# A change to a kernel

A Trainium2 kernel in raw Bass. Each change is traced through the code before it is run; then its result is given, and at the end why.

## The inputs

From the reference program:

~~~python
kernel_name = 'mk_xattn_ffn_d2_seqx_r8_960f4d'
~~~

The reference program's inputs, by name, type and shape:

~~~text
x: float32 [16, 128, 128]
ctx_1024: float32 [16, 77, 128]
L0_xattn_Wq: float32 [128, 128]
L0_xattn_bq: float32 [128]
L0_xattn_Wk: float32 [128, 128]
L0_xattn_bk: float32 [128]
L0_xattn_Wv: float32 [128, 128]
L0_xattn_bv: float32 [128]
L0_xattn_Wo: float32 [128, 128]
L0_xattn_bo: float32 [128]
L0_ffn_wqkv: float32 [2, 128, 1536]
L0_ffn_q_scale: float32 [2, 64]
L0_ffn_k_scale: float32 [2, 64]
L0_ffn_wo: float32 [2, 512, 128]
L0_ffn_ln_g: float32 [2, 128]
L0_ffn_ln_b: float32 [2, 128]
L0_ffn_w1: float32 [2, 128, 682]
L0_ffn_b1: float32 [2, 682]
L0_ffn_w2: float32 [2, 341, 128]
L0_ffn_b2: float32 [2, 128]
L1_xattn_Wq_c: float32 [128, 128]
L1_xattn_bq_c: float32 [128]
L1_xattn_Wk_s: float32 [128, 128]
L1_xattn_bk_s: float32 [128]
L1_xattn_Wv_s: float32 [128, 128]
L1_xattn_bv_s: float32 [128]
L1_xattn_Wq_s: float32 [128, 128]
L1_xattn_bq_s: float32 [128]
L1_xattn_Wk_c: float32 [128, 128]
L1_xattn_bk_c: float32 [128]
L1_xattn_Wv_c: float32 [128, 128]
L1_xattn_bv_c: float32 [128]
L1_xattn_Wg: float32 [128, 256]
L1_xattn_bg: float32 [128]
L1_ffn_w1: float32 [512, 128]
L1_ffn_conv_w: float32 [512, 1, 3]
L1_ffn_conv_b: float32 [512]
L1_ffn_w2: float32 [128, 512]
~~~

## The kernel

This version passes the check below. Parts that the changes do not touch are left out, as marked.

~~~python
from contextlib import ExitStack
import numpy as np
import concourse.bass as bass
from concourse import mybir
F32 = mybir.dt.float32
BF16 = mybir.dt.bfloat16
ALU = mybir.AluOpType
ACT = mybir.ActivationFunctionType
AX = mybir.AxisListType
B, T, D, S = 16, 128, 128, 77
NB = 4
NG = B // NB
LAYERS, HEADS, DH = 2, 8, 64
HALF = HEADS // 2
INNER = HEADS * DH
HID = 341
HT = (128, 128, HID - 256)
DHID = 512
TOPK = int(2 * np.log(T))
MAGIC = 1.5 * 2.0 ** 23
NEG = -1.0e30
LN_EPS = 1e-5
CORR_SCALE = 1.0 / np.sqrt(D)
NBANKS = 8
CONST_COLS = {}
def constant_array():
# ... lines 27 to 32 left out
    dft = np.concatenate([cosines, sines], axis=1)
# ... lines 34 to 58 left out
    at = 0
# ... lines 60 to 64 left out
CONST_WIDTH = max(b for _, b in CONST_COLS.values())
WEIGHTS = {"corr_w": 4 * 128, "corr_bv": 1, "lngb": 2 * LAYERS, "b1": LAYERS * 6, "cb": 7,
# ... lines 67 to 73 left out
def weight_array(i):
# ... lines 75 to 83 left out
    for l in range(LAYERS):
        for j, rows in enumerate(HT):
            for part in range(2):
                at = part * HID + 128 * j
# ... lines 88 to 94 left out
    cross = ("q_c", "k_s", "v_s", "q_s", "k_c", "v_c", "g")
# ... lines 96 to 109 left out
    def __init__(self, sem, per_group, step=1):
        self.sem, self.per_group, self.step = sem, per_group * step, step
# ... lines 112 to 116 left out
class Chain(Signal):
    def __init__(self, sem, per_group):
        super().__init__(sem, per_group)
        self.n = 0
    def link(self, eng, g, ins):
        self.n += 1
        self.raised_by(ins)
        self.wait(eng, g, self.n)
ATTN_BANKS, FF_BANKS, FINISH_BANKS = 4, 2, 2
PAIRS = NB // 2
# ... lines 127 to 142 left out
        part, _, step = word.rpartition(":")
        name, *numbers = step.split(".")
        yield (part or "attn", name, *(int(n) for n in numbers))
def psum_units(part):
# ... lines 147 to 163 left out
    if part == "ff":
        last = [u for u in units if u[1:3] == (LAYERS - 1, PAIRS - 1)]
# ... lines 166 to 170 left out
class Banks:
    def __init__(self, order, tensors, filled, freed):
        self.tensors, self.filled, self.freed = tensors, filled, freed
        self.at = {name: n for n, name in enumerate(order)}
# ... lines 175 to 185 left out
    def fills(self, name, ins):
        ins.then_inc(self.filled[self.at[name] % self.nbanks], 1)
# ... lines 188 to 193 left out
    def frees(self, name, ins):
        ins.then_inc(self.freed[self.at[name] % self.nbanks], 1)
def xattn_ffn_stack_kernel(nc, x, ctx_in, ctxT_in, consts, weights, rows_in, out):
    stack = ExitStack()
    with stack:
        def sb(name, shape, dt=F32):
            return stack.enter_context(nc.sbuf_tensor(name, shape, dt))
        def sem(name):
            return stack.enter_context(nc.semaphore(name))
        cst = sb("cst", [128, CONST_WIDTH])
        def const(name, rows=128):
            a, b = CONST_COLS[name]
            return cst[0:rows, a:b]
        ident = const("ident")
        ident_b = sb("ident_b", [128, 128], BF16)
        mask_b = sb("mask_b", [128, HALF, 128], BF16)
        ones = sb("ones", [128, 128])
        first = WEIGHT_AT["q2"][1]
        late = sb("late_weights", [128, sum(WEIGHTS.values()) - first])
# ... lines 213 to 216 left out
        corr_w = weight("corr_w").rearrange("p (n o) -> p n o", n=4)
        corr_bv = weight("corr_bv")
        lngb = weight("lngb").rearrange("p (a l) -> p a l", a=2)
        b1 = weight("b1").rearrange("p (l a j) -> p l a j", l=LAYERS, a=2)
        cb = weight("cb")
        cw = weight("cw").rearrange("p (n o) -> p n o", n=8)
        wqkv = weight("wqkv").rearrange("p (l f) -> p l f", l=LAYERS)
        wo = weight("wo").rearrange("p (l a d) -> p l a d", l=LAYERS, a=4)
        w2 = weight("w2").rearrange("p (l a d) -> p l a d", l=LAYERS, a=3)
        corr_rows = sb("corr_rows", [1, 2, 128])
        bv_cols = sb("bv_cols", [128, S])
        wvo = sb("wvo", [128, 128])
        bvo = sb("bvo", [S, 128])
        bias_f = sb("bias_f", [128, 2, 128])
        scales = sb("scales", [128, 2, LAYERS, DH])
        rope = sb("rope", [128, LAYERS, 2, 2, DH])
        w1g = sb("w1g", [128, LAYERS, 2 * HID])
        cbs = sb("cbs", [128, 3])
        qsum = sb("qsum", [128, 2])
        qscale = sb("qscale", [128, 6])
        conv_parts = sb("conv_parts", [1, 3, DHID], BF16)
        conv_b3 = sb("conv_b3", [3, DHID], BF16)
# ... lines 239 to 244 stand in the diff
        top8 = sb("top8", [B, 3, 8])
        corr_e = sb("corr_e", [B, 2, 128])
        corr_s = sb("corr_s", [B, 4])
        delay_w = sb("delay_w", [B, 2, 128])
        x0 = sb("x0", [128, NB, 128])
        hank = sb("hank", [S + 1, NB, 128])
        ctxT = sb("ctxT", [128, NB, S])
        ctxF = sb("ctxF", [128, NB, S])
        vprime = sb("vprime", [S + 1, NB, 128])
# ... lines 254 to 257 left out
        xn = sb("xn", [128, NB, 128])
        y0 = sb("y0", [128, NB, 128])
        y1 = sb("y1", [128, NB, 128])
        stats = sb("stats", [128, NB, 6])
        meanvar = sb("meanvar", [128, NB, 2])
# ... lines 263 to 270 left out
        zn = sb("zn", [128, NB, 128])
        znT = sb("znT", [128, NB, 128])
        pause = sb("pause", [128, 1])
        vareps = sb("vareps", [128, NB])
        rstd = sb("rstd", [128, NB])
        minus_half = sb("minus_half", [128, 2 * HEADS])
        yT = sb("yT", [128, NB, 128])
        sq = sb("sq", [128, 2, 2, INNER])
# ... lines 279 to 282 left out
        t_sin = sb("t_sin", [128, 2, 2, INNER])
        qk = sb("qk", [128, 2, 2, INNER])
# ... lines 285 to 288 left out
        prob = sb("prob", [128, 2, 2, HALF, 128])
        probT = sb("probT", [128, 2, HALF, 128])
        rsum = sb("rsum", [128, 2, HEADS])
        o = sb("o", [128, 2, HEADS, DH])
        oT = sb("oT", [128, 2, 4, 128])
        gel = sb("gel", [128, 3, NB * 128])
        hid = sb("hid", [128, 3, NB * 128])
# ... lines 296 to 299 left out
        silb = sb("silb", [128, 2, DHID], BF16)
        silT = sb("silT", [128, NB, 4, 128], BF16)
        amax2 = sb("amax2", [128, 4, NB])
        def within(tensor, at, shape, dt=F32):
            letters = "abcd"[:len(tensor.shape) - 1]
            flat = tensor[:, :] if len(tensor.shape) == 2 else \
                tensor[tuple([slice(None)] * len(tensor.shape))].rearrange(
                    f"p {' '.join(letters)} -> p ({' '.join(letters)})")
            size = int(np.prod(shape[1:]))
            flat = flat[0:shape[0], at:at + size]
            if len(shape) == 2:
                return flat
# ... lines 312 to 328 stand in the diff
        qcT, kcT, vc, aT = (within(cross, 512 * n, [128, NB, 128]) for n in range(4))
        c2sT, s2cT, gt = (within(gated, 512 * n, [128, NB, 128]) for n in range(3))
# ... lines 331 to 336 stand in the diff
        psum = [stack.enter_context(nc.psum_tensor(f"bank{k}", [128, 512], F32)) for k in range(NBANKS)]
        filled = [sem(f"bank{k}_filled") for k in range(NBANKS)]
        freed = [sem(f"bank{k}_freed") for k in range(NBANKS)]
        at = (0, ATTN_BANKS, ATTN_BANKS + FF_BANKS, NBANKS)
        banks, hbanks, fbanks = (Banks(psum_units(part), psum[a:b], filled[a:b], freed[a:b])
                                 for part, a, b in zip(("attn", "ff", "fin"), at, at[1:]))
        delays = nc.dram_tensor("delay_weights", [B, 2 * 128], F32, kind="Internal").ap()
        w_loaded = sem("weights_loaded")
# ... lines 345 to 362 stand in the diff
        s_exp = sem("delay_exponentials_ready")
        s_delay = sem("delay_weights_ready")
        s_stored = sem("delay_weights_stored")
        x_loaded = Signal(sem("x_loaded"), 1, 16)
        ctx_loaded = Signal(sem("ctx_loaded"), 1, 16)
# ... lines 368 to 371 left out
        hvar_ready = Signal(sem("feed_forward_variance_ready"), LAYERS * PAIRS)
        hrstd_ready = Signal(sem("feed_forward_rstd_ready"), LAYERS * PAIRS)
        gel_ready = Signal(sem("gate_ready"), 3 * LAYERS * PAIRS)
# ... lines 375 to 378 left out
        sq_ready = Signal(sem("squares_ready"), 2 * NB * LAYERS)
        ssq_ready = Signal(sem("square_sums_ready"), NB * LAYERS)
        qk_ready = Signal(sem("qk_ready"), 2 * NB * LAYERS)
        nmax_ready = Signal(sem("score_max_ready"), 2 * NB * LAYERS)
# ... lines 383 to 388 left out
        silq_ready = Signal(sem("quantised_hidden_ready"), NB)
        x3_stored = Signal(sem("result_stored"), 1, 16)
        steps = Chain(sem("vector_steps"), VECTOR_STEPS)
        hsteps = Chain(sem("feed_forward_vector_steps"), 2 * LAYERS * PAIRS)
        fsteps = Chain(sem("second_part_vector_steps"), FINISH_STEPS)
# ... lines 394 to 425 stand in the diff
            def load_tokens(g):
                at_x, at_w = g[0], g[1]
                x_loaded.raised_by(sp.dma_start(
                    x0[:, :, :], bass.AP(x.tensor, at_x, [[D, T], [T * D, NB], [1, D]])))
                hank_loaded.raised_by(sp.dma_start(
                    hank[0:S, :, :], bass.AP(delays.tensor, at_w, [[1, S], [2 * T, NB], [1, T]])))
            def load_context(g, dst, loaded):
                loaded.raised_by(sp.dma_start(
                    dst[:, :, :], bass.AP(ctxT_in.tensor, g[2], [[B * S, D], [S, NB], [1, S]])))
            def addresses(g, hold=lambda v: v):
                return hold(g * (NB * T * D)), hold(g * (NB * 2 * T) + T - S), hold(g * (NB * S))
            def turn(ga, gb, more):
                hold = sp.snap if more and gb is not None else (lambda v: v)
                if gb is not None:
                    out_at = addresses(gb, hold)
                if ga is not None:
# ... lines 442 to 444 left out
                if ga is not None:
                    if more:
                        banks.wait_read(sp, ga, "vprime")
                        load_context(ahead, ctxT, ctx_loaded)
                        banks.wait_read(sp, ga, "agg")
                        load_tokens(ahead)
                    if gb is not None:
                        fbanks.wait_read(sp, gb, "g")
                        load_context(here, ctxF, ctxF_loaded)
                if gb is not None:
# ... lines 455 to 464 stand in the diff
            turn(None, NG - 1, False)
            sp.wait_ge(x3_stored.sem, 16 * (NG + 1))
        @block.gpsimd
# ... lines 468 to 475 stand in the diff
            pool.memset(ones3[:, :], 1.0)
            pool.memset(hank[:, :, :], 1.0)
            pool.memset(vx[:, :, :, :], 1.0)
            pool.memset(hid[:, 2, :], 1.0)
# ... lines 480 to 488 stand in the diff
            def rotated(g, i, part):
                (l, b), p = divmod(i, NB), i % 2
                if part == 0:
                    ssq_ready.wait(pool, g, i + 1)
                    pool_steps.link(pool, g, pool.tensor_tensor(rnorm[:, p, :], ssqc[:, p, :], minus_half[:, :],
                                                                ALU.pow))
                banks.wait_read(pool, g, (("q", "k")[part], l, b))
                pool_steps.link(pool, g, pool.tensor_tensor(t_cos[:, p, part, :], t_cos[:, p, part, :],
                                                            t_sin[:, p, part, :], ALU.add))
                if i >= 2:
                    banks.wait_read(pool, g, (("qT", "kT")[part], i - 2))
                qk_ready.raised_by(pool.tensor_tensor(
                    qk[:, p, part, :].rearrange("p (h d) -> p h d", h=HEADS),
                    t_cos[:, p, part, :].rearrange("p (h d) -> p h d", d=DH),
                    rnorm[:, p, part * HEADS:(part + 1) * HEADS].unsqueeze(2).to_broadcast([128, HEADS, DH]),
                    ALU.mult))
            def with_first_residual(g, l, pair):
                if l == 0:
                    hbanks.wait_read(pool, g, ("down", 0, pair))
                    a, b = 2 * pair, 2 * pair + 2
                    xs_ready.raised_by(pool.tensor_tensor(xs[:, a:b, :], x1[:, a:b, :], y0[:, a:b, :], ALU.add))
# ... lines 510 to 522 left out
            def group_turn(ga, gb):
                pool_steps.n = 0
                for part, name, *args in schedule():
                    before = part == "fin" or part == "ff" and tuple(args[0:2]) == (LAYERS - 1, PAIRS - 1)
                    g = gb if before else ga
                    if g is not None and name in work:
                        work[name](g, *args)
                assert ga is None or pool_steps.n == POOL_STEPS, pool_steps.n
            group_turn(0, None)
            with pool.Fori(0, NG - 1) as g:
                group_turn(g + 1, g)
            group_turn(None, NG - 1)
        @block.vector
        def _(dve):
            def link0(ins):
# ... lines 538 to 549 stand in the diff
                    dve.tensor_tensor(rope[:, l, part, 0, :], table[:, part, 0, :], scales[:, part, l, :],
                                      ALU.mult)
                    dve.tensor_tensor(
                        rope[:, l, part, 1, :].rearrange("p (c d) -> p c d", c=2),
# ... lines 554 to 622 stand in the diff
            link0(dve.match_replace(left[:, 0, :], top8[:, 0, :], corr[:, :], -3.0e38))
            link0(dve.max(top8[:, 1, :], left[:, 0, :]))
            link0(dve.memset(top8[:, 2, :], -3.0e38))
            link0(dve.tensor_copy(top8[:, 2, 0:TOPK - 8], top8[:, 1, 0:TOPK - 8]))
            link0(dve.match_replace(left[:, 1, :], top8[:, 2, :], left[:, 0, :], -3.0e38))
            dve.tensor_scalar(corr_s[:, 0:1], top8[:, 0, 0:1], -1.0, None, ALU.mult).then_inc(s_shift, 1)
            dve.wait_ge(s_exp, 1)
            link0(dve.scalar_tensor_tensor(corr_e[:, 1, :], left[:, 1, :], -2.9e38, corr_e[:, 0, :],
                                           ALU.is_le, ALU.mult))
            link0(dve.tensor_reduce(corr_s[:, 1:2], corr_e[:, 1, :], AX.X, ALU.add))
# ... lines 633 to 638 stand in the diff
                chain.link(dve, g, last)
                dve.memset(pause[:, :], 0.0)
                for b in batches:
                    last = dve.bn_aggr(mv[:, b, :], st[:, b, :])
                chain.link(dve, g, last)
                ready.raised_by(dve.tensor_scalar(ve[:, batches[0]:batches[-1] + 1],
                                                  mv[:, batches[0]:batches[-1] + 1, 1], LN_EPS, None, ALU.add))
            def normalise(g, n, src, dst, mv, rs, rs_ready, batches=range(NB)):
                rs_ready.wait(dve, g, n)
                for b in batches:
                    last = dve.tensor_scalar(dst[:, b, :], src(b), mv[:, b, 0:1], rs[:, b:b + 1],
                                             ALU.subtract, ALU.mult)
                return last
            def context_values(g):
                banks.wait_filled(dve, g, "vprime")
                u = banks["vprime"]
                ins = dve.tensor_tensor(vprime[0:S, :, :], u[0:S, :].rearrange("p (b e) -> p b e", b=NB),
                                        bvo[:, :].unsqueeze(1).to_broadcast([S, NB, 128]), ALU.add)
                banks.frees("vprime", ins)
# ... lines 658 to 710 left out
            def shifted_norm(g, l, pair):
# ... lines 712 to 714 left out
                def src(b):
# ... lines 716 to 727 left out
            def stack_output(g, l, pair):
                name, a, b = ("down", l, pair), 2 * pair, 2 * pair + 2
                hbanks.wait_filled(dve, g, name)
                dst, src = (y0, y1) if l < LAYERS - 1 else (x2, xs)
# ... lines 732 to 734 left out
            def z_moments(g):
                hbanks.wait_read(dve, g, ("down", LAYERS - 1, PAIRS - 1))
# ... lines 737 to 772 left out
            def quantised_tokens(g):
                fsteps.link(dve, g, normalise(g, 2, lambda b: x3[:, b, :], zn, fmeanvar, frstd, frstd_ready))
                fsteps.link(dve, g, dve.tensor_reduce(amax[:, 0, :], zn[:, :, :], AX.X, ALU.max,
                                                     apply_absolute_value=True))
                token_scales(g, amax)
                fsteps.link(dve, g, dve.tensor_scalar(amax[:, 3, :], amax[:, 0, :], 1.0 / 127.0, None, ALU.mult))
                for b in range(NB):
                    last = dve.tensor_scalar(yq[:, b, :], zn[:, b, :], amax[:, 1, b:b + 1], MAGIC,
                                             ALU.mult, ALU.add)
                fsteps.link(dve, g, last)
                for b in range(NB):
                    last = dve.tensor_scalar(yd[:, b, :], yq[:, b, :], MAGIC, amax[:, 3, b:b + 1],
                                             ALU.subtract, ALU.mult)
                yd_ready.raised_by(last)
            def quantised_hidden(g, b):
# ... lines 788 to 790 left out
                fsteps.link(dve, g, dve.tensor_reduce(am[:, 0, :], sil[:, p, :], AX.X, ALU.max,
                                                     apply_absolute_value=True))
                token_scales(g, am)
                fsteps.link(dve, g, dve.tensor_scalar(am[:, 3, :], am[:, 0, :], qscale[:, 4:5], None, ALU.mult))
                fsteps.link(dve, g, dve.tensor_scalar(silq[:, p, :], sil[:, p, :], am[:, 1, :], MAGIC,
                                                     ALU.mult, ALU.add))
                silq_ready.raised_by(dve.tensor_scalar(silb[:, p, :], silq[:, p, :], MAGIC, 127.0,
                                                       ALU.subtract, ALU.min))
            def result(g):
                fbanks.wait_filled(dve, g, "ffn")
                for b in range(NB):
                    last = dve.scalar_tensor_tensor(x3[:, b, :], fbanks["ffn"][:, b * 128:b * 128 + 128],
                                                    amax2[:, 3, b:b + 1], x3[:, b, :], ALU.mult, ALU.add)
                fbanks.frees("ffn", last)
            work = {
                "vprime": context_values, "agg": correlated, "rot": rotary, "sm": largest, "o": outputs,
                "wo": attended, "hs": shifted_norm, "gu": gated_hidden, "down": stack_output,
                "z_moments": z_moments, "zn": cross_tokens,
                "s1": lambda g: largest_scores(g, 0), "s2": lambda g: largest_scores(g, 1),
# ... lines 810 to 820 stand in the diff
                assert gb is None or fsteps.n == FINISH_STEPS, fsteps.n
            group_turn(0, None)
            with dve.Fori(0, NG - 1) as g:
                group_turn(g + 1, g)
# ... lines 825 to 838 stand in the diff
                bk.wait_filled(act, g, name)
                ins = act.activation(dst, bk[name][0:rows, 0:cols], ACT.Copy)
                bk.frees(name, ins)
            def tokens_in(g, l, pair):
# ... lines 843 to 845 left out
                act.activation(yT[0:64, a:b, :].rearrange("p b t -> p (b t)"), u[0:64, 0:256], ACT.Copy)
                ins = act.activation(yT[64:128, a:b, 1:T],
                                     u[64:128, 0:256].rearrange("p (b t) -> p b t", b=2)[:, :, 0:T - 1], ACT.Copy)
                banks.frees(name, ins)
            def squares(g, i):
# ... lines 851 to 853 left out
                for part, name in enumerate(("q", "k")):
                    banks.wait_filled(act, g, (name, l, b))
                    sq_ready.raised_by(act.activation(sq[:, p, part, :], banks[(name, l, b)][:, :], ACT.Square))
                banks.wait_filled(act, g, ("v", l, b))
                ins = act.activation(vx[:, b, :, 0:DH],
                                     banks[("v", l, b)][:, :].rearrange("p (h d) -> p h d", h=HEADS), ACT.Copy)
# ... lines 860 to 919 left out
            work = {
# ... lines 921 to 924 left out
                "ks": lambda g: shifted_copy(g, "ks", ksT, cb[:, 1:2], cols=NB * S),
                "vs": lambda g: copy(g, fbanks, "vs", flat(vs), rows=S),
                "qs": lambda g: shifted_copy(g, "qs", qsT, cbs[:, 1:2], cols=NB * S, scale=CORR_SCALE),
# ... lines 928 to 930 left out
                "p1T": lambda g: copy(g, fbanks, "p1T", flat(p1T), rows=S),
# ... lines 932 to 935 left out
            def group_turn(ga, gb):
                for part, name, *args in schedule():
                    before = part == "fin" or part == "ff" and tuple(args[0:2]) == (LAYERS - 1, PAIRS - 1)
                    g = gb if before else ga
                    if g is not None and name in work:
                        work[name](g, *args)
            group_turn(0, None)
            with act.Fori(0, NG - 1) as g:
                group_turn(g + 1, g)
# ... lines 945 to 990 stand in the diff
                for n, part in enumerate(parts):
                    ins = pe.transpose(u[0:rows, n * width:(n + 1) * width], part,
                                       (ident if idn is None else idn)[0:width, 0:width])
                bk.fills(name, ins)
            def whole(g, bk, name, pairs, rows=128, cols=512, read=()):
                bk.wait_for(pe, g, name, read)
                for n, (lhsT, rhs) in enumerate(pairs):
# ... lines 998 to 1000 left out
            def each(g, bk, name, products, rows=128, width=128, read=()):
                bk.wait_for(pe, g, name, read)
                for m, pairs in enumerate(products):
                    for n, (lhsT, rhs) in enumerate(pairs):
# ... lines 1005 to 1007 left out
            def context_values(g):
                ctx_loaded.wait(pe, g, 1)
                each(g, banks, "vprime", [[(ctxT[:, b, :], wvo[:, :])] for b in range(NB)], rows=S)
# ... lines 1011 to 1057 left out
            def shift_tokens(g, l, pair):
# ... lines 1059 to 1061 left out
                at = CONST_COLS["ident"][0]
# ... lines 1063 to 1069 left out
            def gate_and_up(g, l, pair, j):
# ... lines 1071 to 1073 left out
                for n, part in enumerate((1, 0)):
                    at = part * HID + j * 128
# ... lines 1076 to 1126 left out
            def hidden(g, b):
                whole(g, fbanks, ("h", b), [(ydT[:, b, k:k + T], wc[:, k, :]) for k in range(3)]
                      + [(ones3[:, :], conv_b3[:, :])], read=["dT"])
            def hidden_turned(g, b):
                silq_ready.wait(pe, g, b + 1)
                turn(g, fbanks, ("hqT", b), [silb[:, b % 2, a * 128:a * 128 + 128] for a in range(4)],
                     idn=ident_b, dt=BF16)
            def output(g):
                each(g, fbanks, "ffn", [[(silT[:, b, a, :], q2T[:, a, :]) for a in range(4)] for b in range(NB)],
                     read=[("hqT", b) for b in range(NB)])
            work = {
                "vprime": context_values, "agg": correlated, "yT": tokens_in, "qkv": qkv, "turns": turns,
                "scores": scores, "pT": weights_turned, "o": weighted, "oT": out_turned, "wo": project,
                "hs": shift_tokens, "hT": hidden_in, "gu": gate_and_up, "down": down,
                "zT": tokens_turned, "qc": lambda g: token_features(g, "qc", 0),
                "ks": lambda g: context_features(g, "ks", 1), "vs": context_rows,
                "qs": lambda g: context_features(g, "qs", 3), "kc": lambda g: token_features(g, "kc", 4),
# ... lines 1144 to 1156 stand in the diff
_INS = ['x', 'ctx', 'ctxT', 'constants', 'weights', 'rows']
_OUTS = [((B, T, D), 'float32')]
def kernel(**inputs):
    import numpy as _np
    import concourse.bacc as _bacc
# ... lines 1162 to 1166 left out
    laid = {'x': given['x'], 'ctx': given['ctx_1024'], 'ctxT': given['ctx_1024'][:, ::-1].transpose(2, 0, 1),
            'constants': constant_array(), 'weights': weight_array(given), 'rows': row_array(given)}
    for name in _INS:
        a = _np.ascontiguousarray(laid[name])
        arrays[f"in_{name}_dram"] = a
        args.append(nc.dram_tensor(f"in_{name}_dram", a.shape, _mybir.dt.from_np(a.dtype), kind="ExternalInput").ap())
    for i, (shape, dtype) in enumerate(_OUTS):
        dt = _mybir.dt.from_np(_np.dtype(dtype))
        args.append(nc.dram_tensor(f"out_{i}_dram", shape, dt, kind="ExternalOutput").ap())
# ... lines 1176 to 1178 left out
~~~

## The check

Each version is built for the chip and then run in the instruction-level simulator with its race detector on. The run must end, and the outputs must be finite and agree with the reference within bounds. A version can fail by a data race, a semaphore race, a deadlock, NaN or inf, wrong values, a read of memory that it has not written, or a refusal by the build. The simulator fills memory that was never written with NaN and refuses most reads of bytes that still belong to an earlier tile.

## Change 1, to the kernel above

~~~diff
--- before.py
+++ after.py
@@ -239,6 +239,10 @@
         ones3 = sb("ones3", [3, 128], BF16)
         wc = sb("wc", [128, 3, DHID])
         q2T = sb("q2T", [128, 4, 128], BF16)
+        search_stats = sb("search_stats", [128, B, 6])
+        search_moments = sb("search_moments", [128, B, 2])
+        search_vareps = sb("search_vareps", [128, B])
+        search_rstd = sb("search_rstd", [128, B])
         spec = sb("spec", [128, B])
         corr = sb("corr", [B, 128])
         left = sb("left", [B, 2, 128])
@@ -312,17 +316,9 @@
             letters = "abcd"[:len(shape) - 1]
             return flat.rearrange(f"p ({' '.join(letters)}) -> p {' '.join(letters)}",
                                   **{c: n for c, n in zip(letters, shape[1:])})
-        conv_w = within(sq, 0, [128, 3, DHID])
-        ctx = within(sq, 3 * DHID, [S, NB, 128])
         w1 = within(t_cos, 0, [128, LAYERS, 2 * HID])
-        conv_b = within(gel, 1024, [1, DHID])
-        conv_tmp = within(hid, 0, [1, 2, DHID])
-        q1 = within(t_sin, 0, [128, DHID])
-        q2 = within(t_sin, DHID, [128, DHID])
-        spec_t = within(gel, 0, [128, 2, NB, 128])
-        spec_q = within(prob, 0, [128, NB, 128])
-        spec_k = within(prob, 512, [128, NB, 128])
-        spec_junk = within(prob, 1024, [128, NB, 128])
+        x_all = within(qk, 0, [128, B, 128])
+        ctx_all = within(prob, 0, [S, B, 128])
         cross = sb("cross", [128, 4 * 512])
         gated = sb("gated", [128, 5 * 512])
         attn = sb("attn", [128, 3 * NB * S + 3 * 512])
@@ -331,6 +327,14 @@
         mix = within(gated, 3 * 512, [128, 2, NB, 128])
         ksT, qsT, p1 = (within(attn, NB * S * n, [128, NB, S]) for n in range(3))
         vs, p1T, p2 = (within(attn, 3 * NB * S + 512 * n, [S, NB, 128]) for n in range(3))
+        xn_all = within(cross, 0, [128, B, 128])
+        spec_t = [within(buffer, 1024 * n, [128, 2, NB, 128]) for buffer in (gated, attn) for n in range(2)]
+        spec_q, spec_k = (within(probT, 512 * n, [128, NB, 128]) for n in range(2))
+        spec_product = within(oT, 0, [128, NB, 128])
+        conv_w = within(gated, 0, [128, 3, DHID])
+        q1, q2 = (within(gated, (3 + n) * DHID, [128, DHID]) for n in range(2))
+        conv_b = within(cross, 0, [1, DHID])
+        conv_tmp = within(cross, DHID, [1, 2, DHID])
         yq, yd = (within(gated, 512 * n, [128, NB, 128]) for n in range(2))
         sil = within(cross, 0, [128, 2, DHID])
         silq = within(cross, 1024, [128, 2, DHID])
@@ -345,18 +349,24 @@
         c_loaded = sem("constants_loaded")
         conv_loaded = sem("conv_bias_parts_loaded")
         pool_set = sem("pool_constants_set")
-        prep_pe = sem("prep_products_ready")
+        w1_loaded = sem("ff_weights_loaded")
+        q_loaded = sem("quantised_weights_loaded")
+        late_loaded = sem("late_weights_loaded")
+        prep_pe = sem("set_up_products_ready")
+        prep_sums = sem("magnitude_sums_ready")
+        bv_ready = sem("bv_columns_ready")
+        qsum_ready = sem("magnitude_row_sums_ready")
+        conv_split = sem("conv_bias_split")
+        prep_taken = sem("set_up_products_taken")
         prep_dve = Chain(sem("prep_vector_steps"), 0)
-        prep_act = sem("prep_scalar_steps")
-        f_loaded = sem("search_inputs_loaded")
+        f_loaded = sem("search_tokens_loaded")
+        f_ctx_loaded = sem("search_context_loaded")
         f_var = sem("search_variance_ready")
         f_rstd = sem("search_rstd_ready")
         f_norm = sem("search_tokens_normalised")
         f_spec = sem("search_tokens_transformed")
         f_copied = sem("search_transform_copied")
         f_proj = sem("search_projected")
-        f_taken = sem("search_projection_taken")
-        f_chain = Chain(sem("search_vector_steps"), 4)
         s_spec = sem("spectra_ready")
         s_corr = sem("correlation_ready")
         s_shift = sem("correlation_shift_ready")
@@ -394,32 +404,27 @@
         pool_steps = Chain(sem("pool_steps"), POOL_STEPS)
         block = stack.enter_context(nc.Block())
         weight_loads = [0]
-        prep_steps = []
         @block.sync
         def _(sp):
-            def load(dst, src):
-                sp.dma_start(dst, src).then_inc(w_loaded, 16)
-                weight_loads[0] += 1
-            sp.dma_start(cst[:, :], consts).then_inc(c_loaded, 16)
+            def load(dst, src, loaded=w_loaded):
+                sp.dma_start(dst, src).then_inc(loaded, 16)
+                if loaded is w_loaded:
+                    weight_loads[0] += 1
             def packed(name, last=None):
                 return weights[:, WEIGHT_AT[name][0]:WEIGHT_AT[last or name][1]]
             def row(name):
                 return rows_in[:, ROW_AT[name][0]:ROW_AT[name][1]]
+            load(x_all, x.rearrange("b t d -> t b d"), f_loaded)
+            load(cst[:, :], consts, c_loaded)
             load(early[:, :], packed("corr_w", "cb"))
             load(corr_rows[:, :, :].rearrange("p a n -> p (a n)"), rows_in[:, 0:256])
-            load(scales[:, :, :, :].rearrange("p a l d -> p (a l d)"), row("scales")[0].partition_broadcast(128))
-            load(w1.rearrange("p l f -> p (l f)"), packed("w1"))
-            load(q1, packed("q1"))
-            load(q2, packed("q2"))
-            load(conv_w.rearrange("p k c -> p (k c)"), row("conv_w")[0].partition_broadcast(128))
-            load(conv_b[:, :], row("conv_b"))
+            load(ctx_all, ctx_in.rearrange("b t d -> t b d"), f_ctx_loaded)
+            load(w1.rearrange("p l f -> p (l f)"), packed("w1"), w1_loaded)
+            load(scales[:, :, :, :].rearrange("p a l d -> p (a l d)"), row("scales")[0].partition_broadcast(128),
+                 w1_loaded)
             for b in range(NB):
-                load(vprime[S:S + 1, b, :], row("bo"))
-            load(late[:, :], packed("cw", "w2"))
-            with sp.Fori(0, NG) as g:
-                sp.wait_ge(f_spec, g + 1)
-                sp.dma_start(x0[:, :, :], x.rearrange("(g b) t d -> g t b d", b=NB)[g]).then_inc(f_loaded, 16)
-                sp.dma_start(ctx[:, :, :], ctx_in.rearrange("(g b) t d -> g t b d", b=NB)[g]).then_inc(f_loaded, 16)
+                load(vprime[S:S + 1, b, :], row("bo"), late_loaded)
+            load(late[:, :], packed("cw", "w2"), late_loaded)
             sp.wait_ge(s_delay, 1)
             sp.dma_start(delays, delay_w[:, :, :].rearrange("b a t -> b (a t)")).then_inc(s_stored, 16)
             sp.wait_ge(s_stored, 16)
@@ -455,10 +460,18 @@
                     fbanks.wait_read(sp, gb, "ffn")
                     x3_stored.raised_by(sp.dma_start(
                         bass.AP(out.tensor, out_at[0], [[D, T], [T * D, NB], [1, D]]), x3[:, :, :]))
+            sp.wait_ge(pool_set, 1)
             load_tokens(addresses(0))
             load_context(addresses(0), ctxT, ctx_loaded)
             load_context(addresses(0), ctxF, ctxF_loaded)
+            load(q1, packed("q1"), q_loaded)
+            load(q2, packed("q2"), q_loaded)
+            load(conv_w.rearrange("p k c -> p (k c)"), row("conv_w")[0].partition_broadcast(128), q_loaded)
+            load(conv_b[:, :], row("conv_b"), q_loaded)
             turn(0, None, True)
+            sp.wait_ge(conv_split, 1)
+            for n in range(3):
+                sp.dma_start(conv_b3[n:n + 1, :], conv_parts[:, n, :]).then_inc(conv_loaded, 16)
             with sp.Fori(0, NG - 2) as g:
                 turn(g + 1, g, True)
             turn(NG - 1, NG - 2, False)
@@ -468,8 +481,6 @@
         def _(pool):
             for k in range(NBANKS):
                 pool.sem_inc(freed[k], 1)
-            pool.sem_inc(f_spec, 1)
-            pool.sem_inc(s_spec, 1)
             pool.sem_inc(x3_stored.sem, 16)
             pool.memset(minus_half[:, :], -0.5)
             pool.memset(ones[:, :], 1.0)
@@ -480,9 +491,8 @@
             pool.memset(yT[:, :, :], 0.0)
             pool.memset(ydT[:, :, :], 0.0).then_inc(pool_set, 1)
             pool.wait_ge(pool_set, 1)
-            with pool.Fori(0, NG) as g:
-                pool.wait_ge(f_var, g + 1)
-                pool.tensor_tensor(rstd[:, :], vareps[:, :], minus_half[:, 0:NB], ALU.pow).then_inc(f_rstd, 1)
+            pool.wait_ge(f_var, 1)
+            pool.tensor_tensor(search_rstd[:, :], search_vareps[:, :], minus_half[:, :], ALU.pow).then_inc(f_rstd, 1)
             def deviation(g, n, ready, ve, rs, raised, a, b):
                 ready.wait(pool, g, n)
                 raised.raised_by(pool.tensor_tensor(rs[:, a:b], ve[:, a:b], minus_half[:, a:b], ALU.pow))
@@ -538,12 +548,35 @@
                 prep_dve.n += 1
                 ins.then_inc(prep_dve.sem, 1)
                 dve.wait_ge(prep_dve.sem, prep_dve.n)
-            dve.wait_ge(c_loaded, 16)
+            dve.wait_ge(f_loaded, 16)
+            for b in range(B):
+                last = dve.bn_stats(search_stats[:, b, :], x_all[:, b, :])
+            link0(last)
+            for b in range(B):
+                last = dve.bn_aggr(search_moments[:, b, :], search_stats[:, b, :])
+            link0(last)
+            dve.tensor_scalar(search_vareps[:, :], search_moments[:, :, 1], LN_EPS, None, ALU.add).then_inc(f_var, 1)
             dve.wait_ge(w_loaded, 16 * weight_loads[0])
-            dve.wait_ge(pool_set, 1)
-            dve.tensor_copy(ident_b[:, :], ident)
-            dve.tensor_copy(mask_b[:, :, :], const("mask").unsqueeze(1).to_broadcast([128, HALF, 128]))
-            dve.tensor_copy(bv_cols[:, :], corr_bv[:, 0:1].to_broadcast([128, S]))
+            dve.tensor_copy(bv_cols[:, :], corr_bv[:, 0:1].to_broadcast([128, S])).then_inc(bv_ready, 1)
+            dve.wait_ge(f_rstd, 1)
+            for g in range(NG):
+                for b in range(NB * g, NB * g + NB):
+                    last = dve.tensor_scalar(xn_all[:, b, :], x_all[:, b, :], search_moments[:, b, 0:1],
+                                             search_rstd[:, b:b + 1], ALU.subtract, ALU.mult)
+                last.then_inc(f_norm, 1)
+            dve.wait_ge(prep_pe, 1)
+            link0(dve.tensor_copy(bias_f[:, :, :].rearrange("p a o -> p (a o)"), psum[6][:, 0:256]))
+            dve.tensor_copy(wvo[:, :], psum[6][:, 256:384])
+            dve.tensor_copy(bvo[:, :], psum[6][0:S, 384:512])
+            for l in range(LAYERS):
+                for part in range(2):
+                    at = 6 * l + 3 * part
+                    dve.tensor_tensor(b1[:, l, part, 0:2], b1[:, l, part, 0:2],
+                                      psum[7][:, at:at + 2], ALU.add)
+                    last = dve.tensor_tensor(b1[0:HT[2], l, part, 2:3], b1[0:HT[2], l, part, 2:3],
+                                             psum[7][0:HT[2], at + 2:at + 3], ALU.add)
+            last.then_inc(prep_taken, 1)
+            dve.wait_ge(w1_loaded, 32)
             table = const("rope").rearrange("p (a c d) -> p a c d", a=2, c=2)
             for l in range(LAYERS):
                 for part in range(2):
@@ -554,69 +587,21 @@
                         table[:, part, 1, :].rearrange("p (c d) -> p c d", c=2),
                         scales[:, part, l, :].rearrange("p (c d) -> p c d", c=2)[:, ::-1, :], ALU.mult)
                 dve.tensor_scalar(w1g[:, l, :], w1[:, l, :], lngb[:, 0, l:l + 1], None, ALU.mult)
+            for g in range(NG):
+                dve.wait_ge(f_proj, g + 1)
+                dve.tensor_tensor(spec_q[:, :, :], psum[2 * g][:, :].rearrange("p (b c) -> p b c", b=NB),
+                                  bias_f[:, 0, :].unsqueeze(1).to_broadcast([128, NB, 128]), ALU.add)
+                link0(dve.tensor_tensor(
+                    spec_k[:, :, :], psum[2 * g + 1][:, :].rearrange("p (b c) -> p b c", b=NB),
+                    bias_f[:, 1, :].unsqueeze(1).to_broadcast([128, NB, 128]), ALU.add))
+                link0(dve.tensor_tensor(spec_product[:, :, :], spec_q[:, :, :], spec_k[:, :, :], ALU.mult))
+                dve.tensor_reduce(spec[:, g * NB:(g + 1) * NB], spec_product[:, :, :], AX.X,
+                                  ALU.add).then_inc(s_spec, 1)
+            dve.tensor_copy(ident_b[:, :], ident)
+            dve.tensor_copy(mask_b[:, :, :], const("mask").unsqueeze(1).to_broadcast([128, HALF, 128]))
             dve.tensor_scalar(cbs[:, 0:1], cb[:, 0:1], CORR_SCALE, None, ALU.mult)
             dve.tensor_scalar(cbs[:, 1:2], cb[:, 3:4], CORR_SCALE, None, ALU.mult)
             dve.tensor_scalar(cbs[:, 2:3], cb[:, 6:7], 0.5, None, ALU.mult)
-            link0(dve.tensor_copy(conv_parts[:, 0, :], conv_b[:, :]))
-            link0(dve.tensor_tensor(conv_tmp[:, 0, :], conv_b[:, :], conv_parts[:, 0, :], ALU.subtract))
-            link0(dve.tensor_copy(conv_parts[:, 1, :], conv_tmp[:, 0, :]))
-            link0(dve.tensor_tensor(conv_tmp[:, 1, :], conv_tmp[:, 0, :], conv_parts[:, 1, :], ALU.subtract))
-            link0(dve.tensor_copy(conv_parts[:, 2, :], conv_tmp[:, 1, :]))
-            for n, w in enumerate((q1, q2)):
-                last = dve.tensor_reduce(qsum[:, n:n + 1], w, AX.X,
-                                         ALU.add, apply_absolute_value=True)
-            link0(last)
-            dve.wait_ge(prep_pe, 1)
-            link0(dve.tensor_scalar(qscale[:, 0:2], psum[0][:, 0:2], 1.0 / (DHID * D), 1e-5, ALU.mult, ALU.max))
-            link0(dve.reciprocal(qscale[:, 2:4], qscale[:, 0:2]))
-            for n, w in enumerate((q1, q2)):
-                link0(dve.tensor_scalar(w, w, qscale[:, 2 + n:3 + n], MAGIC, ALU.mult, ALU.add))
-                link0(dve.tensor_scalar(w, w, MAGIC, 1.0, ALU.subtract, ALU.min))
-            link0(dve.tensor_scalar(q1, q1, -1.0, None, ALU.max))
-            dve.tensor_scalar(q2T[:, :, :].rearrange("p a o -> p (a o)"), q2, -1.0, None, ALU.max)
-            dve.tensor_scalar(qscale[:, 4:5], qscale[:, 1:2], 1.0 / 127.0, None, ALU.mult)
-            link0(dve.tensor_scalar(conv_w, conv_w, qscale[:, 0:1], None, ALU.mult))
-            for k in range(3):
-                dve.tensor_tensor(wc[:, k, :], q1, conv_w[:, k, :], ALU.mult)
-            dve.wait_ge(prep_pe, 2)
-            dve.tensor_copy(bias_f[:, :, :].rearrange("p a o -> p (a o)"), psum[6][:, 0:256])
-            for l in range(LAYERS):
-                for part in range(2):
-                    at = 6 * l + 3 * part
-                    dve.tensor_tensor(b1[:, l, part, 0:2], b1[:, l, part, 0:2],
-                                      psum[7][:, at:at + 2], ALU.add)
-                    last = dve.tensor_tensor(b1[0:HT[2], l, part, 2:3], b1[0:HT[2], l, part, 2:3],
-                                             psum[7][0:HT[2], at + 2:at + 3], ALU.add)
-            link0(last)
-            dve.tensor_copy(wvo[:, :], psum[3][:, 0:128])
-            link0(dve.tensor_copy(bvo[:, :], psum[3][0:S, 128:256]))
-            prep_steps.append(prep_dve.n)
-            with dve.Fori(0, NG) as g:
-                f_chain.n = 0
-                dve.wait_ge(f_loaded, g * 32 + 32)
-                for b in range(NB):
-                    last = dve.bn_stats(stats[:, b, :], x0[:, b, :])
-                f_chain.link(dve, g, last)
-                dve.memset(pause[:, :], 0.0)
-                for b in range(NB):
-                    last = dve.bn_aggr(meanvar[:, b, :], stats[:, b, :])
-                f_chain.link(dve, g, last)
-                dve.tensor_scalar(vareps[:, :], meanvar[:, :, 1], LN_EPS, None, ALU.add).then_inc(f_var, 1)
-                dve.wait_ge(f_rstd, g + 1)
-                for b in range(NB):
-                    last = dve.tensor_scalar(xn[:, b, :], x0[:, b, :], meanvar[:, b, 0:1], rstd[:, b:b + 1],
-                                             ALU.subtract, ALU.mult)
-                last.then_inc(f_norm, 1)
-                dve.wait_ge(f_proj, g + 1)
-                dve.tensor_tensor(spec_q[:, :, :], psum[2][:, :].rearrange("p (b c) -> p b c", b=NB),
-                                  bias_f[:, 0, :].unsqueeze(1).to_broadcast([128, NB, 128]), ALU.add)
-                f_chain.link(dve, g, dve.tensor_tensor(
-                    spec_k[:, :, :], psum[3][:, :].rearrange("p (b c) -> p b c", b=NB),
-                    bias_f[:, 1, :].unsqueeze(1).to_broadcast([128, NB, 128]), ALU.add))
-                f_chain.link(dve, g, dve.tensor_tensor(spec_junk[:, :, :], spec_q[:, :, :], spec_k[:, :, :],
-                                                       ALU.mult))
-                dve.tensor_reduce(spec[:, bass.ds(g * NB, NB)], spec_junk[:, :, :], AX.X,
-                                  ALU.add).then_inc(s_spec, 1)
             dve.wait_ge(s_corr, 1)
             link0(dve.tensor_copy(corr[:, :], psum[0][0:B, 0:128]))
             link0(dve.max(top8[:, 0, :], corr[:, :]))
@@ -633,6 +618,32 @@
             link0(dve.reciprocal(corr_s[:, 2:3], corr_s[:, 1:2]))
             dve.tensor_scalar(delay_w[:, :, :], corr_e[:, 1, ::-1].unsqueeze(1).to_broadcast([B, 2, 128]),
                               corr_s[:, 2:3], None, ALU.mult).then_inc(s_delay, 1)
+            def magnitudes():
+                dve.wait_ge(q_loaded, 64)
+                for n, w in enumerate((q1, q2)):
+                    last = dve.tensor_reduce(qsum[:, n:n + 1], w, AX.X, ALU.add, apply_absolute_value=True)
+                last.then_inc(qsum_ready, 1)
+                link0(dve.tensor_copy(conv_parts[:, 0, :], conv_b[:, :]))
+                link0(dve.tensor_tensor(conv_tmp[:, 0, :], conv_b[:, :], conv_parts[:, 0, :], ALU.subtract))
+                link0(dve.tensor_copy(conv_parts[:, 1, :], conv_tmp[:, 0, :]))
+                link0(dve.tensor_tensor(conv_tmp[:, 1, :], conv_tmp[:, 0, :], conv_parts[:, 1, :], ALU.subtract))
+                dve.tensor_copy(conv_parts[:, 2, :], conv_tmp[:, 1, :]).then_inc(conv_split, 1)
+            def rounded_weights():
+                dve.wait_ge(prep_sums, 1)
+                link0(dve.tensor_scalar(qscale[:, 0:2], psum[NBANKS - 1][:, 0:2], 1.0 / (DHID * D), 1e-5, ALU.mult,
+                                        ALU.max))
+                link0(dve.reciprocal(qscale[:, 2:4], qscale[:, 0:2]))
+                for n, w in enumerate((q1, q2)):
+                    link0(dve.tensor_scalar(w, w, qscale[:, 2 + n:3 + n], MAGIC, ALU.mult, ALU.add))
+                    link0(dve.tensor_scalar(w, w, MAGIC, 1.0, ALU.subtract, ALU.min))
+                link0(dve.tensor_scalar(q1, q1, -1.0, None, ALU.max))
+            def tap_weights():
+                dve.tensor_scalar(q2T[:, :, :].rearrange("p a o -> p (a o)"), q2, -1.0, None, ALU.max)
+                dve.tensor_scalar(qscale[:, 4:5], qscale[:, 1:2], 1.0 / 127.0, None, ALU.mult)
+                link0(dve.tensor_scalar(conv_w, conv_w, qscale[:, 0:1], None, ALU.mult))
+                for k in range(3):
+                    last = dve.tensor_tensor(wc[:, k, :], q1, conv_w[:, k, :], ALU.mult)
+                link0(last)
             def moments(g, src, chain, st, mv, ve, ready, batches=range(NB)):
                 for b in batches:
                     last = dve.bn_stats(st[:, b, :], src(b))
@@ -810,11 +821,14 @@
                 "p1": lambda g: probabilities(g, 0), "p2": lambda g: probabilities(g, 1),
                 "mix": gated_sum, "mixT": mixed, "quant": quantised_tokens, "hq": quantised_hidden,
                 "ffn": result}
+            first_turn = {"zn": magnitudes, "mix": rounded_weights, "quant": tap_weights}
             def group_turn(ga, gb):
                 steps.n = fsteps.n = 0
                 for part, name, *args in schedule():
                     before = part == "fin" or part == "ff" and tuple(args[0:2]) == (LAYERS - 1, PAIRS - 1)
                     g = gb if before else ga
+                    if gb is None and part == "fin" and name in first_turn:
+                        first_turn[name]()
                     if g is not None and name in work:
                         work[name](g, *args)
                 assert ga is None or steps.n == VECTOR_STEPS, steps.n
@@ -825,14 +839,12 @@
             group_turn(None, NG - 1)
         @block.scalar
         def _(act):
-            act.wait_ge(prep_dve.sem, 5)
-            for n in range(3):
-                act.dma_start(conv_b3[n:n + 1, :], conv_parts[:, n, :]).then_inc(conv_loaded, 16)
-            with act.Fori(0, NG) as g:
-                act.wait_ge(f_spec, g + 2)
-                act.activation(spec_t[:, 0, :, :].rearrange("p b f -> p (b f)"), psum[0][:, :], ACT.Copy)
-                act.activation(spec_t[:, 1, :, :].rearrange("p b f -> p (b f)"), psum[1][:, :],
-                               ACT.Copy).then_inc(f_copied, 1)
+            for g in range(NG):
+                act.wait_ge(f_spec, g + 1)
+                for n in range(2):
+                    ins = act.activation(spec_t[g][:, n, :, :].rearrange("p b f -> p (b f)"),
+                                         psum[2 * g + n][:, :], ACT.Copy)
+                ins.then_inc(f_copied, 1)
             act.wait_ge(s_shift, 1)
             act.activation(corr_e[:, 0, :], corr[:, :], ACT.Exp, bias=corr_s[:, 0:1]).then_inc(s_exp, 1)
             def copy(g, bk, name, dst, rows=128, cols=512):
@@ -945,46 +957,53 @@
             group_turn(None, NG - 1)
         @block.tensor
         def _(pe):
-            pe.wait_ge(pool_set, 1)
             pe.wait_ge(c_loaded, 16)
             pe.wait_ge(w_loaded, 16 * weight_loads[0])
-            pe.wait_ge(prep_dve.sem, 6)
-            pe.matmul(psum[0][:, 0:2], ones[:, :], qsum[:, :], start=True, stop=True).then_inc(prep_pe, 1)
             sums = const("sums", 1)
             for n in range(2):
                 pe.matmul(psum[6][:, n * 128:n * 128 + 128], sums[:, n * 128:n * 128 + 128],
                           corr_rows[:, n, :], start=True, stop=True)
+            pe.matmul(psum[6][:, 256:384], corr_w[:, 2, :], corr_w[:, 3, :], start=True, stop=True)
+            pe.wait_ge(bv_ready, 1)
+            pe.matmul(psum[6][0:S, 384:512], bv_cols[:, :], corr_w[:, 3, :], start=True, stop=True)
+            pe.wait_ge(w1_loaded, 32)
             for l in range(LAYERS):
                 for part in range(2):
                     for j in range(3):
                         at, c = part * HID + j * 128, 6 * l + 3 * part + j
                         ins = pe.matmul(psum[7][0:HT[j], c:c + 1], w1[:, l, at:at + HT[j]], lngb[:, 1, l:l + 1],
                                         start=True, stop=True)
-            pe.matmul(psum[3][:, 0:128], corr_w[:, 2, :], corr_w[:, 3, :], start=True, stop=True)
-            pe.matmul(psum[3][0:S, 128:256], bv_cols[:, :], corr_w[:, 3, :], start=True,
-                      stop=True).then_inc(prep_pe, 1)
-            pe.wait_ge(prep_dve.sem, prep_steps[0])
+            ins.then_inc(prep_pe, 1)
             dft = const("dft")
-            with pe.Fori(0, NG) as g:
+            def transform(g):
                 pe.wait_ge(f_norm, g + 1)
+                if g == 0:
+                    pe.wait_ge(f_ctx_loaded, 16)
+                if g == NG - 1:
+                    pe.wait_ge(prep_taken, 1)
                 for b in range(NB):
-                    pe.matmul(psum[0][:, b * 128:b * 128 + 128], xn[:, b, :], dft, start=True, stop=True)
-                    ins = pe.matmul(psum[1][:, b * 128:b * 128 + 128], ctx[:, b, :], dft[0:S, :], start=True,
-                                    stop=True)
+                    at, u = slice(b * 128, b * 128 + 128), NB * g + b
+                    pe.matmul(psum[2 * g][:, at], xn_all[:, u, :], dft, start=True, stop=True)
+                    ins = pe.matmul(psum[2 * g + 1][:, at], ctx_all[:, u, :], dft[0:S, :], start=True, stop=True)
                 ins.then_inc(f_spec, 1)
+            def projected(g):
                 pe.wait_ge(f_copied, g + 1)
-                pe.wait_ge(s_spec, g + 1)
                 for b in range(NB):
-                    pe.matmul(psum[2][:, b * 128:b * 128 + 128], spec_t[:, 0, b, :], corr_w[:, 0, :], start=True,
-                              stop=True)
-                    ins = pe.matmul(psum[3][:, b * 128:b * 128 + 128], spec_t[:, 1, b, :], corr_w[:, 1, :],
-                                    start=True, stop=True)
+                    for n in range(2):
+                        ins = pe.matmul(psum[2 * g + n][:, b * 128:b * 128 + 128], spec_t[g][:, n, b, :],
+                                        corr_w[:, n, :], start=True, stop=True)
                 ins.then_inc(f_proj, 1)
-            pe.wait_ge(s_spec, NG + 1)
+            transform(0)
+            for g in range(1, NG):
+                transform(g)
+                projected(g - 1)
+            projected(NG - 1)
+            pe.wait_ge(s_spec, NG)
             pe.matmul(psum[0][0:B, 0:128], spec[:, :], const("inverse_dft"), start=True,
                       stop=True).then_inc(s_corr, 1)
+            pe.wait_ge(pool_set, 1)
             pe.wait_ge(s_delay, 1)
-            pe.wait_ge(conv_loaded, 48)
+            pe.wait_ge(late_loaded, 16 * (NB + 1))
             def turn(g, bk, name, parts, rows=128, width=128, idn=None, dt=None, read=()):
                 bk.wait_for(pe, g, name, read)
                 u = bk[name] if dt is None else bk[name][:, :].bitcast(dt)
@@ -1144,13 +1163,21 @@
                 "vc": token_rows, "s1": scores_s1, "s2": scores_s2, "p1T": probabilities_turned,
                 "c2s": context_weighted, "a": interpolated, "s2c": tokens_weighted, "g": gate,
                 "mixT": mixed_turned, "dT": quantised_turned, "h": hidden, "hqT": hidden_turned, "ffn": output}
+            def magnitude_sums():
+                pe.wait_ge(qsum_ready, 1)
+                pe.matmul(psum[NBANKS - 1][:, 0:2], ones[:, :], qsum[:, :], start=True,
+                          stop=True).then_inc(prep_sums, 1)
+            first_turn = {"p1T": magnitude_sums}
             def group_turn(ga, gb):
                 for part, name, *args in schedule():
                     before = part == "fin" or part == "ff" and tuple(args[0:2]) == (LAYERS - 1, PAIRS - 1)
                     g = gb if before else ga
+                    if gb is None and part == "fin" and name in first_turn:
+                        first_turn[name]()
                     if g is not None and name in work:
                         work[name](g, *args)
             group_turn(0, None)
+            pe.wait_ge(conv_loaded, 48)
             with pe.Fori(0, NG - 1) as g:
                 group_turn(g + 1, g)
             group_turn(None, NG - 1)
~~~

### Trace

1. Hunks in order.
   - 239: four search_* tiles, 96+32+16+16 = 160 floats, or 640 bytes a partition.
   - 312/331: set-up views move onto qk, prob, cross, gated, attn, probT and oT.
   - 345: new semaphores.
   - 394/455: SP loads reordered, with a pool_set wait. The q1, q2, conv_w and conv_b loads, and the conv_b3 copies, come later.
   - 468/480: pool drops the initial f_spec and s_spec increments; one search_rstd instruction.
   - 538/554: DVE set-up unrolled over 16 batches and four groups.
   - 633/810: magnitudes, rounded_weights and tap_weights run inside the first turn.
   - 825: ACT loop unrolled.
   - 945/1144: PE set-up uses banks 2g and 2g+1; magnitude_sums uses psum[7].

2. View sizes. x_all is 16·128 = 2048 floats, and qk holds 2·2·512 = 2048. ctx_all is 2048, and prob holds 2·2·4·128 = 2048. xn_all exactly fills cross. spec_t takes 2048 of gated (2560) and 2048 of attn (924+1536 = 2460). spec_q and spec_k fill probT (1024). spec_product takes 512 of oT. conv_w at 0..1535, q1 at 1536 and q2 at 2048 end at 2560 in gated. conv_b and conv_tmp end at 1536 of cross. All fit.

3. Load counts. Default loads are `early` and `corr_rows`, so weight_loads[0] is 2 and the wait is 32. w1_loaded gets two loads and is awaited at 32; q_loaded four, at 64; late_loaded NB+1 = 5, at 80. Each wait asks for the full total, so a partial increment from another DMA cannot satisfy it.

4. Which removed DVE waits left a gap? `dve.wait_ge(c_loaded, 16)` is gone, while `table = const("rope")` and `ident` are still read. Both reads follow `dve.wait_ge(prep_pe, 1)`, and PE raises prep_pe after its own c_loaded wait. The DVE pool_set wait is gone too. Pool computes search_rstd after its own `pool.wait_ge(pool_set, 1)`, and PE waits for pool_set before using `ones`. The constants are covered.

5. Statistics. DVE waits f_loaded, and the 16 bn_stats and 16 bn_aggr each end in link0. search_vareps is [128,16] and minus_half is [128,2*HEADS] = [128,16], so the pow shapes agree. DVE raises bv_ready before awaiting f_rstd, and pool needs only f_var; there is no cycle here.

6. PE's opening. Bank 6 columns 0..511 take two sums, wvo and bvo; bank 7 takes 12 columns. prep_pe is on the last matmul. By the Trainium skill's TensorE page matmuls start and complete in program order, so the single increment covers both banks. DVE reads them and raises prep_taken on its last read. transform(3) writes banks 6 and 7, and is preceded by `if g == NG - 1: pe.wait_ge(prep_taken, 1)`. DVE has issued all four f_norm increments before awaiting prep_pe, so PE can reach every transform.

7. Group loop by hand.
   - g=0: PE awaits f_norm 1 and f_ctx_loaded 16, fills banks 0 and 1, f_spec=1. ACT awaits 1, copies to gated[0:1024], f_copied=1.
   - PE runs transform(1) into banks 2 and 3, then projected(0) awaits f_copied 1 and rewrites banks 0 and 1. f_proj=1, and DVE reads them.
   - g=2 uses banks 4 and 5, and attn[0:1024].
   - g=3 uses banks 6 and 7, with f_spec=4, f_copied=4, f_proj=4, s_spec=4.
   Without pool's extra increments, ACT's g+1 and PE's final NG match exactly. No bank pair is revisited by another group.

8. DVE scratch reuse: spec_q is rewritten at g+1 only after the linked multiply. spec_product is rewritten while the earlier reduction may still be draining? The reduction is followed by two more DVE instructions and a link0 wait before that write; the PSUM page calls VectorE's queue strict FIFO. That separates them.

9. psum[0] for the correlation: PE awaits s_spec 4, after ACT's and DVE's uses. DVE copies it before s_delay, which PE awaits before the stack's banks.

10. Do the later loads overwrite live search data? q1, q2 and conv_w land on gated, conv_b on cross. SP has awaited s_delay and s_stored. s_delay follows s_corr, which follows all PE reads of spec_t and xn_all. The hank load needs pool's memset finished: `sp.wait_ge(pool_set, 1)` supplies that. vprime row S is a separate partition, under late_loaded. The w1 view on t_cos is read by PE before prep_pe and by DVE before rotary work.

11. qk and prob reuse: pool writes qk only after q/k banks that PE fills after s_delay, hence after DVE's last x_all read. ctx_all is read by PE before any scores; prob is fed from those. The stack's probT and oT use likewise lies after s_delay.

12. First-turn hooks. DVE at zn waits q_loaded 64; SP issues those before `turn(0, None, True)`. PE at p1T waits qsum_ready; DVE at mix waits prep_sums. That order is deadlock-free if the schedule has zn, p1T, mix, quant in turn. The schedule string is left out; the finishing data flow (normalised tokens, probabilities, mixture, quantise) requires the same order. link0 does not count in `steps.n` or `fsteps.n`, so the asserts stand.

13. Does SP's `conv_split` wait hold anything back? Its ahead loads for group 1 are issued inside turn(0), before that wait. DVE raises conv_split at zn of the first turn. Three copies bring conv_loaded to 48, and PE awaits that before its loop; conv_b3 is first read in `hidden` for group 0, in the second turn.

14. Bank 7 after magnitude_sums: freed[7] starts at 1 from pool, so no bank semaphore orders DVE's qscale read against the first finishing fill. Could PE overwrite psum[7] too early? zT consumes zn, produced by DVE in the second turn after rounded_weights in program order. If a context product (ks) filled psum[7] ahead of zT, that argument would not apply; the order and psum_units are not printed. The visible `work` dictionary lists zT first, but it sets no order. Earlier bank 7 contents were consumed before s_spec 4.

15. gated and cross during the second turn: c2sT, gt, qcT and sil are finishing tensors that depend on zn of that turn, after tap_weights. wc and q2T are read only after quantised tokens, also later DVE work. qscale[:, 4:5] precedes the closing link0 calls.

16. Weighing: no certain fault appears. The riskiest new access is magnitude_sums' psum[7], closed by zn's order after rounded_weights on the DVE queue, with the unseen schedule as the residual doubt. Next is transform(3) on banks 6 and 7, closed by prep_taken. The forecast is that the version passes; a data race would be the likeliest alternative.

Verdict before the run: it passes the check (chance of passing: 82 in 100).

### Result

The version passed the check.

## Why change 1 passed

A near version failed with a semaphore race:

~~~text
SemaphoreRace: DVE (I-560) waits for semaphore $130 search_inputs_loaded >= 16, which can be met by SP (I-52) (incremented it to 16) and also by SP (I-56) (incremented it to 32): on hardware the wait may pass after either.
~~~

From that version to this one:

~~~diff
--- before.py
+++ after.py
@@ -360,5 +360,6 @@
         prep_taken = sem("set_up_products_taken")
         prep_dve = Chain(sem("prep_vector_steps"), 0)
-        f_loaded = sem("search_inputs_loaded")
+        f_loaded = sem("search_tokens_loaded")
+        f_ctx_loaded = sem("search_context_loaded")
         f_var = sem("search_variance_ready")
         f_rstd = sem("search_rstd_ready")
@@ -418,5 +419,5 @@
             load(early[:, :], packed("corr_w", "cb"))
             load(corr_rows[:, :, :].rearrange("p a n -> p (a n)"), rows_in[:, 0:256])
-            load(ctx_all, ctx_in.rearrange("b t d -> t b d"), f_loaded)
+            load(ctx_all, ctx_in.rearrange("b t d -> t b d"), f_ctx_loaded)
             load(w1.rearrange("p l f -> p (l f)"), packed("w1"), w1_loaded)
             load(scales[:, :, :, :].rearrange("p a l d -> p (a l d)"), row("scales")[0].partition_broadcast(128),
@@ -978,5 +979,5 @@
                 pe.wait_ge(f_norm, g + 1)
                 if g == 0:
-                    pe.wait_ge(f_loaded, 32)
+                    pe.wait_ge(f_ctx_loaded, 16)
                 if g == NG - 1:
                     pe.wait_ge(prep_taken, 1)
~~~

The easiest place to break is the split of the search loads. DVE starts on the tokens alone with `dve.wait_ge(f_loaded, 16)`, while SP has queued the context load behind them with no wait between. What keeps this right is that the context raises its own semaphore: `load(ctx_all, ctx_in.rearrange("b t d -> t b d"), f_ctx_loaded)`, awaited by `pe.wait_ge(f_ctx_loaded, 16)` before the first transform. Each of the two semaphores then receives one load and is awaited at its full 16.

In the near version both loads raised `search_inputs_loaded`, to 16 by I-52 and to 32 by I-56. DVE's wait for 16 (I-560) could be met by either, as the message says. The loads are likely `x_all` and `ctx_all`. PE's wait for 32 was a full total; the message names the partial wait on DVE.

The rule is the message's, and the Trainium skill's DMA page gives the hardware ground: a DMA's engines finish independently, so two DMAs in flight on one semaphore can fill a count before the first has fully landed. DVE could then take statistics of tokens not yet loaded. That harm on a chip was not run, and the simulator pass settles nothing there.

The trace in hindsight. The forecast was right. Step 3 came nearest to the deciding point, here full totals on each semaphore, but listed `w_loaded`, `w1_loaded`, `q_loaded` and `late_loaded` and did not weigh `f_loaded` against `f_ctx_loaded`; step 7 used `f_ctx_loaded 16` only in passing. Recounted, the totals stand: 2, 2, 4 and 5 loads give 32, 32, 64 and 80. Steps 12 and 14 rested on the left-out schedule and bank order, and step 16 took that as its residual doubt. The result shows that no race or hang turned up there in the simulator; it does not show the unseen order itself.

To carry over. When one consumer is changed to start after the first of several queued DMA loads, check that this load has a semaphore of its own, or that every wait on a shared one asks for the total of all loads in flight, or that each increment such a wait does not count is ordered after the wait or after the increments it counted.
